# Rescheduling of the finish and prepare jobs inside each image step, with the token hand-over between pipeline stages reorganised

A Trainium2 kernel in raw Bass, reviewed for correctness before it was run.

## The reference

~~~python
import numpy as np
import jax
import jax.numpy as jnp
def _softmax(x, axis=-1):
    return jax.nn.softmax(x, axis=axis)
def _gelu(x):
    return jax.nn.gelu(x, approximate=True)
def _silu(x):
    return jax.nn.silu(x)
def _sigmoid(x):
    return jax.nn.sigmoid(x)
def _layernorm(x, axis=-1, eps=1e-5):
    m = jnp.mean(x, axis=axis, keepdims=True)
    v = jnp.var(x, axis=axis, keepdims=True)
    return (x - m) / jnp.sqrt(v + eps)
def _scatter_add(tgt, idx, src, axis=0):
    return tgt.at[idx].add(src)
def _segment_sum(src, seg, n):
    return jax.ops.segment_sum(src, seg, n)
kernel_name = 'mk_conv_attn_hybrid_d2_conv_nchw128_bec5f7'
def setup_inputs(seed: int = 0):
    np.random.seed(seed)
    _w = jnp.asarray
    def _rec_inputs():
        import jax
        import jax.numpy as jnp
        _gk = jax.random.key(seed)
        x = -0.0002928 + 1 * jax.random.normal(jax.random.fold_in(_gk, 1), (32, 128, 32, 32), jnp.float32)
        return x
    x = _rec_inputs()
    def _L0_conv_setup():
        import jax, jax.numpy as jnp
        import numpy as np
        PAD = 1
        key = jax.random.key(seed)
        k1, k2, k3 = jax.random.split(key, 3)
        N, C, F, H, W, HH, WW = (32, 128, 128, 32, 32, 3, 3)
        x = jax.random.normal(k1, (N, C, H, W), dtype=jnp.float32)
        weight = jax.random.normal(k2, (F, C, HH, WW), dtype=jnp.float32) * 0.05
        bias = jax.random.normal(k3, (F,), dtype=jnp.float32) * 0.05
        return {'x': x, 'weight': weight, 'bias': bias}
    _L0_conv_all = _L0_conv_setup()
    _L0_conv_in = {k: v for k, v in _L0_conv_all.items() if k in ('weight', 'bias', )}
    del _L0_conv_all
    def _L1_attn_setup():
        import jax, jax.numpy as jnp
        import numpy as np
        B, S, H, D = (8, 1024, 16, 8)
        E, FFN = (H * D, 512)
        NQ_FFN = 8
        EPS = 1e-05
        def _qz_ring(phi):
            c = jnp.cos(phi)
            P = jnp.cumprod(c, axis=-1)
            z0 = jnp.prod(c[..., 1:], axis=-1, keepdims=True)
            return jnp.concatenate([z0, P[..., 1:]], axis=-1)
        def _ln(v, g, b):
            mu = jnp.mean(v, axis=-1, keepdims=True)
            var = jnp.mean((v - mu) ** 2, axis=-1, keepdims=True)
            return (v - mu) * jax.lax.rsqrt(var + EPS) * g + b
        key = jax.random.key(seed)
        ks = jax.random.split(key, 8)
        inp = {'x': jax.random.normal(ks[0], (B, S, E), jnp.float32), 'rx_theta': jax.random.normal(ks[1], (D,), jnp.float32), 'ry_theta': jax.random.normal(ks[2], (NQ_FFN,), jnp.float32), 'w_comb': jax.random.normal(ks[3], (E, E), jnp.float32) / np.sqrt(E), 'b_comb': jnp.zeros((E,), jnp.float32), 'w1': jax.random.normal(ks[4], (FFN, NQ_FFN), jnp.float32) / np.sqrt(NQ_FFN), 'b1': jnp.zeros((FFN,), jnp.float32), 'w2': jax.random.normal(ks[5], (E, FFN), jnp.float32) / np.sqrt(FFN), 'b2': jnp.zeros((E,), jnp.float32), 'g1': jnp.ones((E,), jnp.float32), 'beta1': jnp.zeros((E,), jnp.float32), 'g2': jnp.ones((E,), jnp.float32), 'beta2': jnp.zeros((E,), jnp.float32)}
        return inp
    _L1_attn_all = _L1_attn_setup()
    _L1_attn_in = {k: v for k, v in _L1_attn_all.items() if k in ('rx_theta', 'ry_theta', 'w_comb', 'b_comb', 'w1', 'b1', 'w2', 'b2', 'g1', 'beta1', 'g2', 'beta2', )}
    del _L1_attn_all
    def _L1_ffn_setup():
        import jax, jax.numpy as jnp
        import numpy as np
        B, N, D, C, E, K = (8, 8192, 128, 128, 8, 2)
        key = jax.random.key(seed)
        k0, k1, k2 = jax.random.split(key, 3)
        x = jax.random.normal(k0, (B, N, D), dtype=jnp.float32)
        router_w = jax.random.normal(k1, (D, E), dtype=jnp.float32) * 0.05
        router_b = jnp.zeros((E,), dtype=jnp.float32)
        expert_w = jax.random.normal(k2, (E, D, C), dtype=jnp.float32) * (1.0 / np.sqrt(D))
        expert_b = jnp.zeros((E, C), dtype=jnp.float32)
        return {'x': x, 'router_w': router_w, 'router_b': router_b, 'expert_w': expert_w, 'expert_b': expert_b}
    _L1_ffn_all = _L1_ffn_setup()
    _L1_ffn_in = {k: v for k, v in _L1_ffn_all.items() if k in ('router_w', 'router_b', 'expert_w', 'expert_b', )}
    del _L1_ffn_all
    return {
        "x": x,
        "L0_conv_weight": _L0_conv_in["weight"],
        "L0_conv_bias": _L0_conv_in["bias"],
        "L1_attn_rx_theta": _L1_attn_in["rx_theta"],
        "L1_attn_ry_theta": _L1_attn_in["ry_theta"],
        "L1_attn_w_comb": _L1_attn_in["w_comb"],
        "L1_attn_b_comb": _L1_attn_in["b_comb"],
        "L1_attn_w1": _L1_attn_in["w1"],
        "L1_attn_b1": _L1_attn_in["b1"],
        "L1_attn_w2": _L1_attn_in["w2"],
        "L1_attn_b2": _L1_attn_in["b2"],
        "L1_attn_g1": _L1_attn_in["g1"],
        "L1_attn_beta1": _L1_attn_in["beta1"],
        "L1_attn_g2": _L1_attn_in["g2"],
        "L1_attn_beta2": _L1_attn_in["beta2"],
        "L1_ffn_router_w": _L1_ffn_in["router_w"],
        "L1_ffn_router_b": _L1_ffn_in["router_b"],
        "L1_ffn_expert_w": _L1_ffn_in["expert_w"],
        "L1_ffn_expert_b": _L1_ffn_in["expert_b"],
    }
def reference(x, L0_conv_weight, L0_conv_bias, L1_attn_rx_theta, L1_attn_ry_theta, L1_attn_w_comb, L1_attn_b_comb, L1_attn_w1, L1_attn_b1, L1_attn_w2, L1_attn_b2, L1_attn_g1, L1_attn_beta1, L1_attn_g2, L1_attn_beta2, L1_ffn_router_w, L1_ffn_router_b, L1_ffn_expert_w, L1_ffn_expert_b):
    import jax
    import jax.numpy as jnp
    def _L0_conv_ref(x, weight, bias):
        import jax, jax.numpy as jnp
        import numpy as np
        PAD = 1
        N, C, H, W = x.shape
        F, _, HH, WW = weight.shape
        pad = PAD
        out_H = H - HH + 1 + 2 * pad
        out_W = W - WW + 1 + 2 * pad
        HHH = max(out_H, HH)
        WWW = max(out_W, WW)
        init_H = H + 2 * pad + HHH - 1
        init_W = W + 2 * pad + WWW - 1
        xp = jnp.pad(x, ((0, 0), (0, 0), (pad, init_H - pad - H), (pad, init_W - pad - W)))
        wp = jnp.pad(weight, ((0, 0), (0, 0), (0, init_H - HH), (0, init_W - WW)))
        xf = jnp.fft.rfft2(xp)
        wf = jnp.fft.rfft2(wp)
        of = jnp.einsum('nchw,fchw->nfhw', xf, jnp.conj(wf))
        out = jnp.fft.irfft2(of, s=(init_H, init_W))[..., :out_H, :out_W]
        return out + bias[None, :, None, None]
    def _L1_attn_ref(x, rx_theta, ry_theta, w_comb, b_comb, w1, b1, w2, b2, g1, beta1, g2, beta2):
        import jax, jax.numpy as jnp
        import numpy as np
        B, S, H, D = (8, 1024, 16, 8)
        E, FFN = (H * D, 512)
        NQ_FFN = 8
        EPS = 1e-05
        def _qz_ring(phi):
            c = jnp.cos(phi)
            P = jnp.cumprod(c, axis=-1)
            z0 = jnp.prod(c[..., 1:], axis=-1, keepdims=True)
            return jnp.concatenate([z0, P[..., 1:]], axis=-1)
        def _ln(v, g, b):
            mu = jnp.mean(v, axis=-1, keepdims=True)
            var = jnp.mean((v - mu) ** 2, axis=-1, keepdims=True)
            return (v - mu) * jax.lax.rsqrt(var + EPS) * g + b
        Bs, Ss, Es = x.shape
        heads = x.reshape(Bs, Ss, H, D)
        qkv = _qz_ring(heads + rx_theta)
        q = jnp.transpose(qkv, (0, 2, 1, 3))
        scores = jnp.einsum('bhsd,bhtd->bhst', q, q) / np.sqrt(D)
        attn = jax.nn.softmax(scores, axis=-1)
        ctx = jnp.einsum('bhst,bhtd->bhsd', attn, q)
        ctx = jnp.transpose(ctx, (0, 2, 1, 3)).reshape(Bs, Ss, Es)
        attn_out = ctx @ w_comb.T + b_comb
        x1 = _ln(x + attn_out, g1, beta1)
        zf = jnp.cos(x1[..., :NQ_FFN]) * jnp.cos(ry_theta)
        h = jax.nn.relu(zf @ w1.T + b1)
        ffn_out = h @ w2.T + b2
        return _ln(x1 + ffn_out, g2, beta2)
    def _L1_ffn_ref(x, router_w, router_b, expert_w, expert_b):
        import jax, jax.numpy as jnp
        import numpy as np
        B, N, D, C, E, K = (8, 8192, 128, 128, 8, 2)
        router_probs = jax.nn.softmax(x @ router_w + router_b, axis=-1)
        top_p, top_i = jax.lax.top_k(router_probs, K)
        top_p = top_p / jnp.sum(top_p, axis=-1, keepdims=True)
        expert_out = jnp.einsum('bnd,edc->bnec', x, expert_w) + expert_b
        gathered = jnp.take_along_axis(expert_out, top_i[..., None], axis=2)
        return jnp.einsum('bnk,bnkc->bnc', top_p, gathered)
    def _gn(v, G=32, eps=1e-5):
        B_, C_, H_, W_ = v.shape
        g = v.reshape(B_, G, C_ // G, H_, W_)
        m = jnp.mean(g, axis=(2, 3, 4), keepdims=True)
        s = jnp.var(g, axis=(2, 3, 4), keepdims=True)
        return ((g - m) / jnp.sqrt(s + eps)).reshape(v.shape)
    def _ln_c(v, eps=1e-6):
        m = jnp.mean(v, axis=1, keepdims=True)
        s = jnp.var(v, axis=1, keepdims=True)
        return (v - m) / jnp.sqrt(s + eps)
    def _ln_t(v, eps=1e-5):
        m = jnp.mean(v, axis=-1, keepdims=True)
        s = jnp.var(v, axis=-1, keepdims=True)
        return (v - m) / jnp.sqrt(s + eps)
    def _to_tokens(v):
        B_, C_, H_, W_ = v.shape
        return v.reshape(B_, C_, H_ * W_).transpose(0, 2, 1)
    def _from_tokens(t, like):
        B_, C_, H_, W_ = like.shape
        return t.transpose(0, 2, 1).reshape(B_, C_, H_, W_)
    x = x + _L0_conv_ref(_gn(x), L0_conv_weight, L0_conv_bias)
    t = _to_tokens(x)
    t = t + _L1_attn_ref(_ln_t(t), L1_attn_rx_theta, L1_attn_ry_theta, L1_attn_w_comb, L1_attn_b_comb, L1_attn_w1, L1_attn_b1, L1_attn_w2, L1_attn_b2, L1_attn_g1, L1_attn_beta1, L1_attn_g2, L1_attn_beta2)
    t = t + _L1_ffn_ref(_ln_t(t), L1_ffn_router_w, L1_ffn_router_b, L1_ffn_expert_w, L1_ffn_expert_b)
    x = _from_tokens(t, x)
    return x
_drawn_inputs = setup_inputs
def setup_inputs(seed=0):
    import zlib
    import numpy as np
    out = dict(_drawn_inputs(seed))
    spreads = {'L1_attn_b_comb': (0.0, 0.1),
     'L1_attn_b1': (0.0, 0.1),
     'L1_attn_b2': (0.0, 0.1),
     'L1_attn_g1': (1.0, 0.2),
     'L1_attn_beta1': (0.0, 0.1),
     'L1_attn_g2': (1.0, 0.2),
     'L1_attn_beta2': (0.0, 0.1),
     'L1_ffn_router_b': (0.0, 0.1),
     'L1_ffn_expert_b': (0.0, 0.336)}
    factors = {}
    for name, (base, spread) in spreads.items():
        noise = np.random.default_rng([zlib.crc32(name.encode()), seed]).standard_normal(out[name].shape)
        drawn = base * np.exp(spread * noise) if base else spread * noise
        out[name] = jnp.asarray(drawn.astype(out[name].dtype))
    for name, factor in factors.items():
        out[name] = (out[name] * factor).astype(out[name].dtype)
    return out
~~~

## The kernel before

This version passed the check below.

Parts that the change does not touch are left out, as marked.

~~~python
import math
from contextlib import ExitStack
import numpy as np
import concourse.bass as bass
from concourse import mybir
F32 = mybir.dt.float32
F16 = mybir.dt.float16
BF16 = mybir.dt.bfloat16
ALU = mybir.AluOpType
ACT = mybir.ActivationFunctionType
AX = mybir.AxisListType
IMAGES, C, SIDE, TOKENS = 32, 128, 32, 1024
PADDED = SIDE + 2
GROUP_CHANNELS = 4
BLOCKS = TOKENS // 128
HALF = TOKENS // 2
HEADS, D = 16, 8
QUADS = HEADS // 4
FEATURES, HIDDEN, CHUNKS = 8, 512, 4
PARTS = 3
STACK = PARTS * PARTS * FEATURES
EXPERTS, CHOSEN = 8, 2
GROUPS = QUADS * 2 * BLOCKS
PAIRS = 2 * GROUPS
RING = 4
STRIP = 32
SPLIT = 1024.0
SCORE_SCALE = 1.0 / (math.sqrt(D) * SPLIT * SPLIT)
ROUND = 1.5 * 2.0 ** 23
TURN_HI = 6.28125
TURN_LO = 2.0 * math.pi - 6.28125
HALF_SINE = (0.7071067781556869, -0.029462767169504807, 0.00036827228376790403,
             -2.1886103953064436e-06, 7.195782692868076e-09)
EPS = 1e-5
def schedule():
    jobs = [(2, "attend", "key", 3, v) for v in range(2)]
    jobs += [(i, "finish", "context", i, 0) for i in range(BLOCKS)]
    jobs += [(3, "prepare", "mean", 0, 0), (5, "prepare", "spread", 0, 0)]
    jobs += [(8, "finish", "turn_context", i, 0) for i in range(2)]
    jobs += [(9, "finish", "combine", i, 0) for i in range(2)]
    jobs += [(10 + (3 * i + j) // 2, "prepare", "conv", i, j) for i in range(2) for j in range(3)]
    jobs += [(13, "prepare", "tokens", i, 0) for i in range(2)]
    jobs += [(25, "finish", "features", 0, 0)]
    jobs += [(26 + 2 * i + j // 2, "finish", "hidden", i, j) for i in range(2) for j in range(CHUNKS)]
    jobs += [(30 + i, "finish", "project", i, 0) for i in range(2)]
    jobs += [(33, "prepare", "key", 0, v) for v in range(2)]
    jobs += [(34, "prepare", "key", 1, v) for v in range(2)]
    jobs += [(40, "finish", "turn_tokens", i, 0) for i in range(2)]
    jobs += [(41, "finish", "route", i, 0) for i in range(2)]
    jobs += [(45, "finish", "turn_gates", 0, 0)]
    jobs += [(46, "finish", "expert_bias", i, 0) for i in range(2)]
    jobs += [(49, "prepare", "key", 2, v) for v in range(2)]
    jobs += [(47 + 2 * i + j, "finish", "expert", i, j) for i in range(BLOCKS) for j in range(2)]
    jobs += [(63, "finish", "image", i, 0) for i in range(2)]
    return sorted(jobs, key=lambda job: job[0])
JOBS = schedule()
LAST_TAPS = 2
def numbered(stages):
    out, number = [], 0
    for group, stage, kind, i, j in JOBS:
        if stage in stages:
            out.append((group, kind, i, j, number))
            number += not (kind == "conv" and j < LAST_TAPS)
    return out, number
STEADY = ("attend", "prepare", "finish")
def stages_of(b):
    if not isinstance(b, int):
        return STEADY
    return (("attend",) if 0 <= b < IMAGES else ()) + (("prepare",) if b + 1 < IMAGES else ()) \
        + (("finish",) if b >= 1 else ())
def before(b, count):
    if isinstance(b, int):
        return sum(count(stages_of(s)) for s in range(-1, b))
    first = count(stages_of(-1)) + count(stages_of(0))
    return (b - 1) * count(STEADY) + first
def conv_hybrid(nc, x, conv_w, conv_b, group_mean, identity, theta, ry, w_comb, b_comb, w1, b1, w2, b2,
                g1, beta1, g2, beta2, router_w, router_b, expert_w, expert_b, earlier, out):
    ctx = ExitStack()
    with ctx:
        def sb(name, shape, dtype=F32):
            return ctx.enter_context(nc.sbuf_tensor(name, shape, dtype))
        def sem(name):
            return ctx.enter_context(nc.semaphore(name))
# ... lines 84 to 91 left out
        w_combine = sb("w_combine", [C, C])
        bias_combine = sb("bias_combine", [128, C])
        w_hidden = sb("w_hidden", [STACK, HIDDEN], BF16)
        bias_hidden = sb("bias_hidden", [128, CHUNKS])
        w_project = sb("w_project", [128, CHUNKS, C])
        bias_project = sb("bias_project", [128, C])
        gain1 = sb("gain1", [128, C])
        offset1 = sb("offset1", [128, C])
        gain2 = sb("gain2", [128, C])
        offset2 = sb("offset2", [128, C])
        w_router = sb("w_router", [C, EXPERTS])
        bias_router = sb("bias_router", [128, EXPERTS])
# ... lines 104 to 114 left out
        layer0 = sb("layer0", [C, TOKENS])
        tokens_new = sb("tokens_new", [128, BLOCKS, C])
        normed_new = sb("normed_new", [128, BLOCKS, C])
        scratch = sb("scratch", [128, CHUNKS, TOKENS])
        angle, turns = (scratch[:, n, :].rearrange("p (a c) -> p a c", a=BLOCKS) for n in range(2))
        cosine = scratch[:, 2, :].rearrange("p (a c) -> p a c", a=BLOCKS)
# ... lines 121 to 127 left out
        sums = sb("sums", [128, QUADS, TOKENS])
        tokens_mid = sb("tokens_mid", [128, BLOCKS, C])
        tokens_old = sb("tokens_old", [128, BLOCKS, C])
        normed_old = sb("normed_old", [128, BLOCKS, C])
        weight_inv = sb("weight_inv", [128, 2, HEADS])
        context = sb("context", [128, BLOCKS, C])
# ... lines 134 to 144 left out
        feature_t = sb("feature_t", [STACK, TOKENS], BF16)
        hidden = scratch
        w_hidden_rest = scratch[0:FEATURES, 0, :].rearrange("p (a f) -> p a f", a=2)
        w_hidden_part = scratch[0:FEATURES, 1:3, :].rearrange("p a f -> p (a f)").bitcast(BF16) \
            [:, 0:PARTS * HIDDEN].rearrange("p (a f) -> p a f", a=PARTS)
        projected = attended
        normed2 = sb("normed2", [128, BLOCKS, C])
        x2 = sb("x2", [128, BLOCKS, C])
        normed3, normed3_t = context, context_t
# ... lines 154 to 172 left out
        scores = [ctx.enter_context(nc.psum_tensor(f"scores{n}", [128, 2 * HALF], F32)) for n in range(2)]
        sums_acc = ctx.enter_context(nc.psum_tensor("sums_acc", [128, 2, HALF], F32))
        bank = [ctx.enter_context(nc.psum_tensor(f"bank{n}", [128, HALF], F32)) for n in range(2)]
# ... lines 176 to 211 left out
        FILLS = 8
        def everywhere(row):
            return row[:, :].unsqueeze(1).broadcast_to([128, BLOCKS, row.shape[1]])
        def finishes(b):
            return before(b, lambda stages: int("finish" in stages))
        def job_counter(b):
# ... lines 218 to 220 left out
            return jobs, base, where
        def wait(engine, semaphore, value):
            if not isinstance(value, int) or value > 0:
                engine.wait_ge(semaphore, value)
# ... lines 225 to 233 left out
        def _(sp):
# ... lines 235 to 240 left out
            def step(b):
                stages = stages_of(b)
                jobs, base, where = job_counter(b)
                if "prepare" in stages:
                    wait(sp, normed_ready, b + 1)
                    sp.dma_start(image[:], x[b + 1, :, :]).then_inc(image_loaded, 16)
                if "finish" in stages:
                    wait(sp, job_taken, base + where["image", 1, 0] + 1)
                    sp.dma_start(out[b - 1, :, :], image_out[:]).then_inc(image_stored, 16)
            steps(sp, step)
            sp.wait_ge(image_stored, 16 * IMAGES)
        @block.tensor
        def _(pe):
            pe.wait_ge(weights_loaded, 16 * len(loads))
            pe.wait_ge(filled, FILLS)
            pe.wait_ge(w_hidden_stacked, 16 * PARTS * PARTS)
            def score_pair(b, group, pair):
                quad, half, blk = group // 16, group // 8 % 2, group % 8
                wait(pe, probs_ready, b * PAIRS + 2 * group + pair - 1)
                for n in range(2):
                    head = 2 * pair + n
# ... lines 262 to 267 left out
            def first_scores(b):
                pe.wait_ge(head_ready, b * QUADS + 1)
                score_pair(b, 0, 0)
                score_pair(b, 0, 1)
            def sum_group(b, group):
                quad, half, blk = group // 16, group // 8 % 2, group % 8
                unit = 2 * quad + half
                if blk == 0:
                    wait(pe, sums_saved, b * 2 * QUADS + unit - 1)
                pe.wait_ge(probs_ready, b * PAIRS + 2 * group + 2)
                for head in range(4):
                    pair = 2 * group + head // 2
                    last = nc.tensor.matmul(sums_acc[STRIP * head:STRIP * (head + 1), half, :],
                                            values[:, blk, 4 * quad + head, :],
                                            probs[:, pair % RING, (head % 2) * HALF:(head % 2 + 1) * HALF],
                                            start=(blk == 0), stop=(blk == BLOCKS - 1))
                last.then_inc(probs_used, 1)
            def job(b, base, where, kind, i, j, number):
# ... lines 286 to 288 left out
                if kind != "conv" or j == 0:
                    wait(pe, job_taken, base + number - 1)
                if kind == "mean":
                    pe.wait_ge(moments_ready, b + 2)
# ... lines 293 to 296 left out
                elif kind == "conv":
                    if j == 0:
                        pe.wait_ge(padded_ready, b + 2)
                    for tap in range(3 * j, 3 * j + 3):
                        row = i * SIDE // 2 + tap // 3
                        last = nc.tensor.matmul(to[:, :], w_conv[:, tap, :],
                                                padded[:, row:row + SIDE // 2, tap % 3:tap % 3 + SIDE],
                                                start=(tap == 0), stop=(tap == 8))
                elif kind in ("tokens", "turn_context", "turn_tokens", "image"):
                    if kind == "tokens":
                        taken("conv", i, LAST_TAPS)
                    elif kind == "turn_context":
                        taken("context", 4 * i + 3, 0)
                    elif kind == "turn_tokens":
                        pe.wait_ge(normed3_ready, finishes(b) + 1)
                    else:
                        taken("expert", 4 * i + 3, 1)
                    source = {"turn_context": context, "turn_tokens": normed3, "image": mixed}
                    for n in range(4):
                        blk = 4 * i + n
                        piece = layer0[:, 128 * blk:128 * (blk + 1)] if kind == "tokens" else source[kind][:, blk, :]
                        last = nc.tensor.transpose(to[:, 128 * n:128 * (n + 1)], piece, ident[:])
                elif kind == "key":
                    of_next = 0 if i == QUADS - 1 else 1
                    pe.wait_ge(halves_ready, b + 1 + of_next)
# ... lines 322 to 331 left out
                elif kind == "combine":
                    taken("turn_context", i, 0)
                    for n in range(4):
                        last = nc.tensor.matmul(to[:, 128 * n:128 * (n + 1)],
                                                context_t[:, 128 * (4 * i + n):128 * (4 * i + n + 1)],
                                                w_combine[:], start=True, stop=True)
                elif kind == "features":
                    pe.wait_ge(feature_ready, finishes(b) + 1)
                    for blk in range(BLOCKS):
                        last = nc.tensor.transpose(to[0:STACK, :].bitcast(BF16)[:, 128 * blk:128 * (blk + 1)],
                                                   feature_stack[:, blk, :, :, :].rearrange("p a b f -> p (a b f)"),
                                                   ident_bf16[:])
                elif kind == "turn_gates":
                    pe.wait_ge(gates_ready, finishes(b) + 1)
                    last = nc.tensor.transpose(to[:, 0:128], gates_wide[:].rearrange("p z a e -> p (z a e)"), ident[:])
                elif kind == "hidden":
                    taken("features", 0, 0)
                    last = nc.tensor.matmul(to[:, :], w_hidden[:, 128 * j:128 * (j + 1)],
                                            feature_t[:, i * HALF:(i + 1) * HALF], start=True, stop=True)
                elif kind == "project":
                    taken("hidden", i, CHUNKS - 1)
                    for n in range(4):
                        at = 128 * (4 * i + n)
                        for chunk in range(CHUNKS):
                            last = nc.tensor.matmul(to[:, 128 * n:128 * (n + 1)], hidden[:, chunk, at:at + 128],
                                                    w_project[:, chunk, :],
                                                    start=(chunk == 0), stop=(chunk == CHUNKS - 1))
                elif kind == "route":
                    taken("turn_tokens", i, 0)
                    for n in range(4):
                        last = nc.tensor.matmul(to[:, EXPERTS * n:EXPERTS * (n + 1)],
                                                normed3_t[:, 128 * (4 * i + n):128 * (4 * i + n + 1)],
                                                w_router[:], start=True, stop=True)
                elif kind == "expert_bias":
                    taken("turn_gates", 0, 0)
                    last = nc.tensor.matmul(to[:, :], gates_t[:],
                                            bias_expert[:, 4 * i:4 * i + 4, :].rearrange("p a c -> p (a c)"),
                                            start=True, stop=True)
                elif kind == "expert":
                    last = nc.tensor.matmul(to[:, :], normed3_t[:, 128 * i:128 * (i + 1)],
                                            w_expert[:, j * HALF:(j + 1) * HALF], start=True, stop=True)
                if kind != "conv" or j == LAST_TAPS:
                    last.then_inc(job_ready, 1)
            def step(b):
                stages = stages_of(b)
                jobs, base, where = job_counter(b)
                for group in range(GROUPS):
                    if "attend" in stages:
                        if group + 1 < GROUPS:
                            if (group + 1) % 16 == 0:
                                pe.wait_ge(head_ready, b * QUADS + (group + 1) // 16 + 1)
                            score_pair(b, group + 1, 0)
                            score_pair(b, group + 1, 1)
                        sum_group(b, group)
                    for at, kind, i, j, number in jobs:
                        if at == group:
                            job(b, base, where, kind, i, j, number)
                if "prepare" in stages:
                    first_scores(b + 1)
            steps(pe, step)
        @block.scalar
        def _(act):
            def gate_exponentials(b):
                act.wait_ge(below_ready, finishes(b) + 1)
                nc.scalar.activation(weight[:], below[:], ACT.Exp).then_inc(weight_ready, 1)
            def step(b):
                stages = stages_of(b)
                for pair in range(PAIRS):
                    if "attend" in stages:
                        act.wait_ge(scores_ready, b * PAIRS + pair + 1)
                        if pair % 2 == 0:
                            wait(act, probs_used, b * GROUPS + pair // 2 - RING // 2 + 1)
                        nc.scalar.activation(probs[:, pair % RING, :], scores[pair % 2][:, :], ACT.Exp,
                                             scale=SCORE_SCALE).then_inc(probs_ready, 1)
                    if pair == 2 * 43 and "finish" in stages:
                        gate_exponentials(b)
            steps(act, step)
        @block.gpsimd
        def _(pool):
            nc.gpsimd.memset(minus_half[:], -0.5).then_inc(filled, 1)
            nc.gpsimd.memset(eps[:], EPS).then_inc(filled, 1)
            nc.gpsimd.memset(padded[:], 0.0).then_inc(filled, 1)
            pool.wait_ge(filled, FILLS)
            pool.wait_ge(weights_loaded, 16 * len(loads))
            done = [0]
            def link(instruction):
                instruction.then_inc(pool_step, 1)
                done[0] += 1
                pool.wait_ge(pool_step, done[0])
            def layer_rstd(b, n):
                base = before(b, lambda stages: ("prepare" in stages) + 3 * ("finish" in stages))
                pool.wait_ge(stats_ready, base + n + 1)
                link(nc.gpsimd.tensor_tensor(variance[:], token_stats[:, :, 1], eps[:], ALU.add))
                nc.gpsimd.tensor_tensor(rstd[:], variance[:], minus_half[:], ALU.pow).then_inc(rstd_ready, 1)
            def step(b):
                stages = stages_of(b)
                jobs, base, where = job_counter(b)
                done[0] = 0
                n = 0
                if "prepare" in stages:
                    pool.wait_ge(job_taken, base + where["spread", 0, 0] + 1)
                    link(nc.gpsimd.tensor_tensor(group_rstd[:, 0:1], group_stats[:, 3:4], eps[:, 0:1], ALU.add))
                    nc.gpsimd.tensor_tensor(group_rstd[:, 1:2], group_rstd[:, 0:1], minus_half[:, 0:1],
                                            ALU.pow).then_inc(group_rstd_ready, 1)
                if "finish" in stages:
                    layer_rstd(b, n)
                    n += 1
                    link(nc.gpsimd.tensor_tensor(tokens_old[:], tokens_mid[:], everywhere(offset2), ALU.add))
                if "attend" in stages:
                    wait(pool, normed_ready, b + 1)
                    nc.gpsimd.tensor_tensor(normed_old[:], normed_new[:], everywhere(bias_combine), ALU.add)
                    nc.gpsimd.tensor_copy(tokens_mid[:], tokens_new[:]).then_inc(moved_on, 1)
                if "finish" in stages:
                    pool.wait_ge(normed1_ready, finishes(b) + 1)
                    link(nc.gpsimd.tensor_tensor(normed1[:], normed1[:], everywhere(gain1), ALU.mult))
                    nc.gpsimd.tensor_tensor(x1[:], normed1[:], everywhere(offset1), ALU.add).then_inc(x1_ready, 1)
                    pool.wait_ge(x1_ready, finishes(b) + 1)
                    nc.gpsimd.tensor_tensor(x1_bias[:], x1[:], everywhere(bias_project),
                                            ALU.add).then_inc(x1_bias_ready, 1)
                if "prepare" in stages:
                    layer_rstd(b, n)
                    n += 1
                if "finish" in stages:
                    layer_rstd(b, n)
                    n += 1
                    pool.wait_ge(normed2_ready, finishes(b) + 1)
                    link(nc.gpsimd.tensor_tensor(normed2[:], normed2[:], everywhere(gain2), ALU.mult))
                    nc.gpsimd.tensor_tensor(x2[:], normed2[:], tokens_old[:], ALU.add).then_inc(x2_ready, 1)
                    layer_rstd(b, n)
                pool.sem_clear(pool_step)
            steps(pool, step)
        @block.vector
        def _(dve):
            done = [0]
            def link(instruction):
                instruction.then_inc(vector_step, 1)
                done[0] += 1
                dve.wait_ge(vector_step, done[0])
            def reduce_angle(w, turn):
                link(nc.vector.tensor_scalar(turn, w, 1.0 / (2.0 * math.pi), ROUND, ALU.mult, ALU.add))
                link(nc.vector.tensor_scalar(turn, turn, ROUND, None, ALU.subtract))
                link(nc.vector.scalar_tensor_tensor(w, turn, -TURN_HI, w, ALU.mult, ALU.add))
                return nc.vector.scalar_tensor_tensor(w, turn, -TURN_LO, w, ALU.mult, ALU.add)
            def half_sine(w, square, to):
                link(nc.vector.tensor_tensor(square, w, w, ALU.mult))
                link(nc.vector.tensor_scalar(to, square, HALF_SINE[-1], None, ALU.mult))
                for coefficient in HALF_SINE[-2:0:-1]:
                    link(nc.vector.scalar_tensor_tensor(to, to, coefficient, square, ALU.add, ALU.mult))
            def from_half_sine(w, square, to):
                link(nc.vector.scalar_tensor_tensor(w, to, HALF_SINE[0], w, ALU.add, ALU.mult))
                link(nc.vector.tensor_tensor(square, w, w, ALU.mult))
                return nc.vector.tensor_scalar(to, square, -1.0, 1.0, ALU.mult, ALU.add)
            def split(whole, parts, rest):
                link(nc.vector.tensor_copy(parts[0], whole))
# ... lines 486 to 491 left out
            nc.vector.memset(values[:, :, :, D:D + 1], 1.0).then_inc(filled, 1)
            dve.wait_ge(weights_loaded, 16 * len(loads))
            nc.vector.tensor_copy(ident16[:], ident[:]).then_inc(filled, 1)
            nc.vector.tensor_copy(ident_bf16[:], ident[:]).then_inc(filled, 1)
# ... lines 496 to 500 left out
            cos_ry = ry_angle[:, 2, :]
            dve.wait_ge(filled, FILLS)
            dve.wait_ge(w_hidden_stacked, 16 * PARTS * PARTS)
            dve.sem_clear(vector_step)
            def channel_moments(b):
                dve.wait_ge(image_loaded, 16 * (b + 2))
                nc.vector.bn_stats(pixel_stats[:, 0, :], image[:, 0:HALF])
                link(nc.vector.bn_stats(pixel_stats[:, 1, :], image[:, HALF:TOKENS]))
                nc.vector.bn_aggr(channel_stats[:], pixel_stats[:].rearrange("p a s -> p (a s)")).then_inc(moments_ready, 1)
            def normalise_image(b):
                dve.wait_ge(group_rstd_ready, b + 2)
                nc.vector.tensor_scalar(padded[:, 1:SIDE + 1, 1:SIDE + 1],
                                        image[:].rearrange("p (r c) -> p r c", c=SIDE),
                                        group_stats[:, 0:1], group_rstd[:, 1:2],
                                        ALU.subtract, ALU.mult).then_inc(padded_ready, 1)
            def layer_norm(b, n, source, target):
                base = before(b, lambda stages: ("prepare" in stages) + 3 * ("finish" in stages))
                for blk in range(BLOCKS - 1):
                    nc.vector.bn_stats(block_stats[:, blk, :], source[:, blk, :])
# ... lines 520 to 522 left out
                last.then_inc(stats_ready, 1)
                dve.wait_ge(rstd_ready, base + n + 1)
                for blk in range(BLOCKS):
                    last = nc.vector.tensor_scalar(target[:, blk, :], source[:, blk, :], token_stats[:, blk, 0:1],
# ... lines 527 to 556 left out
            def pick_experts(b):
# ... lines 558 to 566 left out
                link(nc.vector.tensor_tensor(tied[:], tied[:], is_earlier[:].unsqueeze(1).broadcast_to(all_pairs),
                                             ALU.mult))
                link(nc.vector.tensor_tensor(ahead_of[:], ahead_of[:], tied[:], ALU.add))
                link(nc.vector.tensor_reduce(rank[:], ahead_of[:], axis=AX.X, op=ALU.add))
                dve.wait_ge(weight_ready, finishes(b) + 1)
                link(nc.vector.scalar_tensor_tensor(chosen[:], rank[:], float(CHOSEN), weight[:], ALU.is_lt, ALU.mult))
                link(nc.vector.tensor_reduce(chosen_sum[:], chosen[:], axis=AX.X, op=ALU.add))
                link(nc.vector.reciprocal(chosen_inv[:], chosen_sum[:]))
                nc.vector.tensor_tensor(gates, chosen[:], chosen_inv[:].unsqueeze(2).broadcast_to(gate_shape),
                                        ALU.mult).then_inc(gates_ready, 1)
            def save_sums(b, unit):
                quad, half = unit // 2, unit % 2
                dve.wait_ge(probs_used, b * GROUPS + BLOCKS * (unit + 1))
                nc.vector.tensor_copy(sums[:, quad, half * HALF:(half + 1) * HALF],
                                      sums_acc[:, half, :]).then_inc(sums_saved, 1)
            def take(b, base, stages, kind, i, j, number):
# ... lines 583 to 588 left out
                def taken_by_self():
                    dve.wait_ge(job_taken, base + number + 1)
                dve.wait_ge(job_ready, base + number + 1)
                if kind == "mean":
                    taken(nc.vector.tensor_copy(group_stats[:, 0:1], frm[:, 0:1]))
                    taken_by_self()
                    link(nc.vector.tensor_tensor(group_stats[:, 1:2], channel_stats[:, 0:1], group_stats[:, 0:1],
                                                 ALU.subtract))
                    nc.vector.scalar_tensor_tensor(group_stats[:, 2:3], group_stats[:, 1:2], group_stats[:, 1:2],
                                                   channel_stats[:, 1:2], ALU.mult, ALU.add).then_inc(deviation_ready, 1)
                elif kind == "spread":
                    taken(nc.vector.tensor_copy(group_stats[:, 3:4], frm[:, 0:1]))
                    normalise_image(b)
                elif kind == "conv":
                    taken(nc.vector.scalar_tensor_tensor(layer0[:, columns], frm[:, :], bias_conv[:, 0:1],
                                                         image[:, columns], ALU.add, ALU.add))
                elif kind == "tokens":
                    if i == 0:
                        wait(dve, moved_on, b + 1)
                    taken(nc.vector.tensor_copy(tokens_new[:, blocks, :], by_token))
                    if i == 1:
                        taken_by_self()
                        layer_norm(b, int("finish" in stages), tokens_new, normed_new).then_inc(normed_ready, 1)
                elif kind == "key":
                    taken(nc.vector.tensor_copy((queries if j else keys)[:, i, :], frm[:, :].bitcast(F16)))
                    if j == 1:
                        nc.vector.tensor_copy(values[:, :, 4 * i:4 * i + 4, 0:D],
                                              product[:].rearrange("p (a h) d -> p a h d", a=BLOCKS)
                                              [:, :, 4 * i:4 * i + 4, :]).then_inc(head_ready, 1)
                elif kind == "context":
                    by_head = frm[:, :].rearrange("p (h s) -> p h s", s=STRIP)
                    link(nc.vector.reciprocal(weight_inv[:, i % 2, :], by_head[:, :, D]))
                    taken(nc.vector.tensor_tensor(context[:, i, :].rearrange("p (h d) -> p h d", d=D),
                                                  by_head[:, :, 0:D],
                                                  weight_inv[:, i % 2, :].unsqueeze(2).broadcast_to([128, HEADS, D]),
                                                  ALU.mult))
                elif kind == "turn_context":
                    taken(nc.vector.tensor_copy(context_t[:, columns], frm[:, :]))
                elif kind == "combine":
                    taken(nc.vector.tensor_tensor(attended[:, blocks, :], by_token, normed_old[:, blocks, :], ALU.add))
                    if i == 1:
                        taken_by_self()
                        layer_norm(b, 0, attended, normed1).then_inc(normed1_ready, 1)
                elif kind == "features":
                    taken(nc.vector.tensor_copy(feature_t[:], frm[0:STACK, :].bitcast(BF16)))
                elif kind == "hidden":
                    taken(nc.vector.tensor_scalar(hidden[:, j, columns], frm[:, :], bias_hidden[:, j:j + 1], 0.0,
                                                  ALU.add, ALU.max))
                elif kind == "project":
                    if i == 0:
                        dve.wait_ge(x1_bias_ready, finishes(b) + 1)
                    taken(nc.vector.tensor_tensor(projected[:, blocks, :], by_token, x1_bias[:, blocks, :], ALU.add))
                    if i == 1:
                        taken_by_self()
                        layer_norm(b, 1 + int("prepare" in stages), projected, normed2).then_inc(normed2_ready, 1)
                elif kind == "turn_tokens":
                    taken(nc.vector.tensor_copy(normed3_t[:, columns], frm[:, :]))
                elif kind == "route":
                    taken(nc.vector.tensor_tensor(
                        logits[:, blocks, :], frm[:, 0:4 * EXPERTS].rearrange("p (a e) -> p a e", a=4),
                        bias_router[:].unsqueeze(1).broadcast_to([128, 4, EXPERTS]), ALU.add))
                    if i == 1:
                        taken_by_self()
                        pick_experts(b)
                elif kind == "turn_gates":
                    taken(nc.vector.tensor_copy(gates_t[:], frm[0:BLOCKS * EXPERTS, 0:128]))
                elif kind == "expert_bias":
                    taken(nc.vector.tensor_tensor(mixed[:, blocks, :], by_token, x2[:, blocks, :], ALU.add))
                    if i == 1:
                        taken_by_self()
                elif kind == "expert":
                    for n in range(4):
                        expert = 4 * j + n
                        last = nc.vector.scalar_tensor_tensor(mixed[:, i, :], frm[:, 128 * n:128 * (n + 1)],
                                                              gates[:, i, expert:expert + 1], mixed[:, i, :],
                                                              ALU.mult, ALU.add)
                        if n < 3:
                            link(last)
                    taken(last)
                    taken_by_self()
                elif kind == "image":
                    if i == 0:
                        wait(dve, image_stored, 16 * finishes(b))
                    taken(nc.vector.tensor_copy(image_out[:, columns], frm[:, :]))
            def step(b):
                stages = stages_of(b)
                jobs, base, where = job_counter(b)
                done[0] = 0
                for group in range(GROUPS):
                    if group % 8 == 0 and group and "attend" in stages:
                        save_sums(b, group // 8 - 1)
                    if group == 2 and "prepare" in stages:
                        channel_moments(b)
                    if "prepare" in stages:
                        if group == 15:
                            dve.wait_ge(normed_ready, b + 2)
                            link(nc.vector.tensor_tensor(angle, normed_new[:], everywhere(shift), ALU.add))
                            link(reduce_angle(angle, turns))
                        if group == 18:
                            half_sine(angle, turns, cosine)
                        if group == 20:
                            link(from_half_sine(angle, turns, cosine))
                        if group == 21:
                            cosine_products()
                        if group == 23:
                            split_products()
                    if "finish" in stages:
                        if group == 16:
                            dve.wait_ge(x1_ready, finishes(b) + 1)
                            link(nc.vector.tensor_copy(feature_angle[:], x1[:, :, 0:FEATURES]))
                            link(reduce_angle(feature_angle[:], feature_turns[:]))
                            half_sine(feature_angle[:], feature_turns[:], feature_cos[:])
                            link(from_half_sine(feature_angle[:], feature_turns[:], feature_cos[:]))
                            stack_features()
                        if group == 36:
                            dve.wait_ge(x2_ready, finishes(b) + 1)
                            layer_norm(b, 2 + int("prepare" in stages), x2, normed3).then_inc(normed3_ready, 1)
                    for at, kind, i, j, number in jobs:
                        if at == group and (kind != "conv" or j == LAST_TAPS):
                            take(b, base, stages, kind, i, j, number)
                if "attend" in stages:
                    save_sums(b, 2 * QUADS - 1)
                dve.sem_clear(vector_step)
            steps(dve, step)
def kernel(x, L0_conv_weight, L0_conv_bias, L1_attn_rx_theta, L1_attn_ry_theta, L1_attn_w_comb, L1_attn_b_comb,
           L1_attn_w1, L1_attn_b1, L1_attn_w2, L1_attn_b2, L1_attn_g1, L1_attn_beta1, L1_attn_g2, L1_attn_beta2,
           L1_ffn_router_w, L1_ffn_router_b, L1_ffn_expert_w, L1_ffn_expert_b):
    import concourse.bacc as bacc
    from concourse.bass_utils import run_bass_kernel_spmd
    def rows(row, times=1):
        return np.tile(np.asarray(row)[None, :], (128, times))
    bias_blocks = np.zeros((BLOCKS, EXPERTS, BLOCKS, C), np.float32)
    for blk in range(BLOCKS):
        bias_blocks[blk, :, blk, :] = np.asarray(L1_ffn_expert_b)
    laid_out = {
# ... lines 724 to 733 left out
        "w1": np.asarray(L1_attn_w1).T,
        "b1": np.asarray(L1_attn_b1).reshape(CHUNKS, 128).T,
        "w2": np.asarray(L1_attn_w2).reshape(C, CHUNKS, 128).transpose(2, 1, 0),
        "b2": rows(L1_attn_b2),
        "g1": rows(L1_attn_g1),
# ... lines 739 to 745 left out
        "earlier": np.tile(np.tril(np.ones((EXPERTS, EXPERTS), np.float32), -1)[None], (128, 1, 1)),
# ... lines 747 to 749 left out
    for name, array in laid_out.items():
        array = np.ascontiguousarray(array)
        arrays[f"in_{name}"] = array
        args.append(nc.dram_tensor(f"in_{name}", array.shape, mybir.dt.from_np(array.dtype), kind="ExternalInput").ap())
    out = nc.dram_tensor("out_image", (IMAGES, C, TOKENS), F32, kind="ExternalOutput").ap()
# ... lines 755 to 758 left out
~~~

## The change

The change moves the feed-forward and expert work of the previous image earlier in each step and spreads the expert jobs over the later groups. The layer norm, angle, cosine and key work of the next image moves later, so the vector engine's load is more even across the 64 groups. GpSimd now computes `x1` and `x1_bias` before its slack work. The copy of `tokens_new` into `tokens_mid` moves to the vector engine, just before the next image's tokens overwrite `tokens_new`.

~~~diff
--- before.py
+++ after.py
@@ -38,20 +38,18 @@
     jobs += [(3, "prepare", "mean", 0, 0), (5, "prepare", "spread", 0, 0)]
     jobs += [(8, "finish", "turn_context", i, 0) for i in range(2)]
     jobs += [(9, "finish", "combine", i, 0) for i in range(2)]
     jobs += [(10 + (3 * i + j) // 2, "prepare", "conv", i, j) for i in range(2) for j in range(3)]
-    jobs += [(13, "prepare", "tokens", i, 0) for i in range(2)]
-    jobs += [(25, "finish", "features", 0, 0)]
-    jobs += [(26 + 2 * i + j // 2, "finish", "hidden", i, j) for i in range(2) for j in range(CHUNKS)]
-    jobs += [(30 + i, "finish", "project", i, 0) for i in range(2)]
-    jobs += [(33, "prepare", "key", 0, v) for v in range(2)]
-    jobs += [(34, "prepare", "key", 1, v) for v in range(2)]
-    jobs += [(40, "finish", "turn_tokens", i, 0) for i in range(2)]
-    jobs += [(41, "finish", "route", i, 0) for i in range(2)]
-    jobs += [(45, "finish", "turn_gates", 0, 0)]
-    jobs += [(46, "finish", "expert_bias", i, 0) for i in range(2)]
-    jobs += [(49, "prepare", "key", 2, v) for v in range(2)]
-    jobs += [(47 + 2 * i + j, "finish", "expert", i, j) for i in range(BLOCKS) for j in range(2)]
+    jobs += [(17, "finish", "features", 0, 0)]
+    jobs += [(17, "prepare", "tokens", i, 0) for i in range(2)]
+    jobs += [(18 + 2 * i + j // 2, "finish", "hidden", i, j) for i in range(2) for j in range(CHUNKS)]
+    jobs += [(22 + i, "finish", "project", i, 0) for i in range(2)]
+    jobs += [(32, "finish", "turn_tokens", i, 0) for i in range(2)]
+    jobs += [(33, "finish", "route", i, 0) for i in range(2)]
+    jobs += [(37, "finish", "turn_gates", 0, 0)]
+    jobs += [(38, "finish", "expert_bias", i, 0) for i in range(2)]
+    jobs += [(39 + 3 * (2 * i + j) // 2, "finish", "expert", i, j) for i in range(BLOCKS) for j in range(2)]
+    jobs += [(56 + h, "prepare", "key", h, v) for h in range(3) for v in range(2)]
     jobs += [(63, "finish", "image", i, 0) for i in range(2)]
     return sorted(jobs, key=lambda job: job[0])
 JOBS = schedule()
 LAST_TAPS = 2
@@ -402,9 +400,9 @@
                         if pair % 2 == 0:
                             wait(act, probs_used, b * GROUPS + pair // 2 - RING // 2 + 1)
                         nc.scalar.activation(probs[:, pair % RING, :], scores[pair % 2][:, :], ACT.Exp,
                                              scale=SCORE_SCALE).then_inc(probs_ready, 1)
-                    if pair == 2 * 43 and "finish" in stages:
+                    if pair == 2 * 35 and "finish" in stages:
                         gate_exponentials(b)
             steps(act, step)
         @block.gpsimd
         def _(pool):
@@ -435,26 +433,26 @@
                                             ALU.pow).then_inc(group_rstd_ready, 1)
                 if "finish" in stages:
                     layer_rstd(b, n)
                     n += 1
-                    link(nc.gpsimd.tensor_tensor(tokens_old[:], tokens_mid[:], everywhere(offset2), ALU.add))
-                if "attend" in stages:
-                    wait(pool, normed_ready, b + 1)
-                    nc.gpsimd.tensor_tensor(normed_old[:], normed_new[:], everywhere(bias_combine), ALU.add)
-                    nc.gpsimd.tensor_copy(tokens_mid[:], tokens_new[:]).then_inc(moved_on, 1)
-                if "finish" in stages:
                     pool.wait_ge(normed1_ready, finishes(b) + 1)
                     link(nc.gpsimd.tensor_tensor(normed1[:], normed1[:], everywhere(gain1), ALU.mult))
                     nc.gpsimd.tensor_tensor(x1[:], normed1[:], everywhere(offset1), ALU.add).then_inc(x1_ready, 1)
                     pool.wait_ge(x1_ready, finishes(b) + 1)
                     nc.gpsimd.tensor_tensor(x1_bias[:], x1[:], everywhere(bias_project),
                                             ALU.add).then_inc(x1_bias_ready, 1)
+                    nc.gpsimd.tensor_tensor(tokens_old[:], tokens_mid[:], everywhere(offset2), ALU.add)
+                if "attend" in stages:
+                    wait(pool, normed_ready, b + 1)
+                    nc.gpsimd.tensor_tensor(normed_old[:], normed_new[:], everywhere(bias_combine),
+                                            ALU.add).then_inc(moved_on, 1)
+                if "finish" in stages:
+                    layer_rstd(b, n)
+                    n += 1
                 if "prepare" in stages:
                     layer_rstd(b, n)
                     n += 1
                 if "finish" in stages:
-                    layer_rstd(b, n)
-                    n += 1
                     pool.wait_ge(normed2_ready, finishes(b) + 1)
                     link(nc.gpsimd.tensor_tensor(normed2[:], normed2[:], everywhere(gain2), ALU.mult))
                     nc.gpsimd.tensor_tensor(x2[:], normed2[:], tokens_old[:], ALU.add).then_inc(x2_ready, 1)
                     layer_rstd(b, n)
@@ -603,13 +601,14 @@
                     taken(nc.vector.scalar_tensor_tensor(layer0[:, columns], frm[:, :], bias_conv[:, 0:1],
                                                          image[:, columns], ALU.add, ALU.add))
                 elif kind == "tokens":
                     if i == 0:
-                        wait(dve, moved_on, b + 1)
+                        if "attend" in stages:
+                            dve.wait_ge(moved_on, b + 1)
+                            nc.vector.tensor_copy(tokens_mid[:], tokens_new[:])
                     taken(nc.vector.tensor_copy(tokens_new[:, blocks, :], by_token))
                     if i == 1:
                         taken_by_self()
-                        layer_norm(b, int("finish" in stages), tokens_new, normed_new).then_inc(normed_ready, 1)
                 elif kind == "key":
                     taken(nc.vector.tensor_copy((queries if j else keys)[:, i, :], frm[:, :].bitcast(F16)))
                     if j == 1:
                         nc.vector.tensor_copy(values[:, :, 4 * i:4 * i + 4, 0:D],
@@ -639,9 +638,9 @@
                         dve.wait_ge(x1_bias_ready, finishes(b) + 1)
                     taken(nc.vector.tensor_tensor(projected[:, blocks, :], by_token, x1_bias[:, blocks, :], ALU.add))
                     if i == 1:
                         taken_by_self()
-                        layer_norm(b, 1 + int("prepare" in stages), projected, normed2).then_inc(normed2_ready, 1)
+                        layer_norm(b, 1, projected, normed2).then_inc(normed2_ready, 1)
                 elif kind == "turn_tokens":
                     taken(nc.vector.tensor_copy(normed3_t[:, columns], frm[:, :]))
                 elif kind == "route":
                     taken(nc.vector.tensor_tensor(
@@ -679,29 +678,31 @@
                         save_sums(b, group // 8 - 1)
                     if group == 2 and "prepare" in stages:
                         channel_moments(b)
                     if "prepare" in stages:
-                        if group == 15:
+                        if group == 26:
+                            layer_norm(b, 2 * int("finish" in stages), tokens_new, normed_new).then_inc(normed_ready, 1)
+                        if group == 40:
                             dve.wait_ge(normed_ready, b + 2)
                             link(nc.vector.tensor_tensor(angle, normed_new[:], everywhere(shift), ALU.add))
                             link(reduce_angle(angle, turns))
-                        if group == 18:
+                        if group == 43:
                             half_sine(angle, turns, cosine)
-                        if group == 20:
+                        if group == 46:
                             link(from_half_sine(angle, turns, cosine))
-                        if group == 21:
+                        if group == 48:
                             cosine_products()
-                        if group == 23:
+                        if group == 51:
                             split_products()
                     if "finish" in stages:
-                        if group == 16:
+                        if group == 14:
                             dve.wait_ge(x1_ready, finishes(b) + 1)
                             link(nc.vector.tensor_copy(feature_angle[:], x1[:, :, 0:FEATURES]))
                             link(reduce_angle(feature_angle[:], feature_turns[:]))
                             half_sine(feature_angle[:], feature_turns[:], feature_cos[:])
                             link(from_half_sine(feature_angle[:], feature_turns[:], feature_cos[:]))
                             stack_features()
-                        if group == 36:
+                        if group == 29:
                             dve.wait_ge(x2_ready, finishes(b) + 1)
                             layer_norm(b, 2 + int("prepare" in stages), x2, normed3).then_inc(normed3_ready, 1)
                     for at, kind, i, j, number in jobs:
                         if at == group and (kind != "conv" or j == LAST_TAPS):
~~~

## The check

The check is the build for the chip, then a run in the instruction-level simulator with its race detector on. The run must end, and the outputs must be finite and agree with the reference within bounds. The ways it can end:

A. it passes
B. a data race: two accesses to the same memory (SBUF, PSUM or DRAM) that nothing orders, a PSUM bank conflict among them
C. a semaphore race: a wait that different increments can meet, or an increment or clear that is not ordered with a wait and can change what the wait sees
D. deadlock or hang: instructions wait on each other for ever, whether the build finds the cycle, the simulator stops, or the run times out
E. NaN or inf turns up in an output or on the way
F. wrong values: finite, but they differ from the reference by more than the check allows
G. a read of memory that was never written or still holds another tile's data, or an access out of bounds
H. the build refuses the kernel: no space, an operand or instruction that the hardware rules do not allow, or a check of the builder such as low-precision accumulation
I. the chip stops the program with an error

## The review, before the run

**Job numbering and banks.** The counted jobs are still 2 attend, 12 prepare and 48 finish, all even. The three tap jobs of each conv half share one number, and groups 10 to 12 hold nothing else, so no other job takes that number. `39 + 3 * (2 * i + j) // 2` gives 39, 40, 42 … 61, after `expert_bias` at 38 and before `image` at 63. Safe.

**Layer-norm counters.** In a steady step DVE runs n=0 (combine, 9), 1 (project, 23), 2 (tokens, 26), 3 (x2, 29). Pool calls `layer_rstd` in the same order. Step 0 uses n=0 only; steps 31 and 32 use 0, 1, 2. Counts match.

**Scratch sharing.** `hidden` is written at 18–21 and read by project at 22–23. DVE has taken project's `job_ready` before angle work starts at 40. Keys already read their halves after `hidden` was written in the old order, so the halves and `product` cannot live in scratch. Safe.

**Keys.** Keys 0–2 run at 56–58, after quads 0–2 finish at group 47. `split_products` at 51 precedes them. `first_scores(b + 1)` needs `head_ready` at 4(b+1)+1, which key 0 supplies. Safe.

**Deadlock.** ACT's gate at pair 70 waits for route at group 33. PE at group 33 needs at most 68 probability pairs, and ACT has issued 71. DVE's `moved_on` wait at 17 needs only Pool work fed by group 9. `x2_ready` at 29 needs statistics from 23 and 26. No cycle.

**normed_old and normed_new.** Pool writes `normed_old` after `stats_ready` from combine, so the old value has been read. DVE rewrites `normed_new` at 26, after `moved_on`. In step 31, project's `rstd_ready` orders `normed_old` before step 32 reads it. `tokens_old` is no longer linked, but the linked `variance` instruction follows it before `x2` reads it.

**tokens_mid: least trusted.** Pool used to run `tensor_copy(tokens_mid[:], tokens_new[:])` under `if "attend" in stages`, so it ran in steps 0 to 31. The copy now sits inside `elif kind == "tokens"`, and that job belongs to stage "prepare". `stages_of` grants prepare only when `b + 1 < IMAGES`, so tokens jobs exist only in steps -1 to 30. The inner `if "attend" in stages` leaves the copy running in steps 0 to 30.

- Step 30: `tokens_mid` receives image 30, then `tokens_new` receives image 31.
- Step 31 (attend, finish): there is no tokens job, so no copy. Pool uses `tokens_mid` for image 30, correctly.
- Step 32 (finish image 31): Pool computes `tokens_old = tokens_mid + offset2`, and `tokens_mid` still holds image 30.

`x2` for image 31 is then its own normalised FFN output plus the residual tokens of image 30. That feeds normed3, the router, the experts and the output. Nothing stalls, since `moved_on` merely goes unwaited in step 31. Everything stays finite and initialised. The last of 32 images gets a residual of order one from a different image, far outside any tolerance. No other line in the diff copies `tokens_new` in the final attend step.

**Second doubt.** DVE issues `tensor_copy(tokens_mid[:], tokens_new[:])` and then writes `tokens_new[:, blocks, :]` with no `link` between. This is a same-engine write after read. The Trainium skill's VectorE page reports stale data for same-engine read-after-write; this is the other direction, on an in-order engine. A strict detector might still flag it, in step 0, before any comparison. The old Pool code did link its read of `tokens_mid` before overwriting it, and `weight_inv` is double-buffered, which leaves real weight on that outcome. The Pool read of `tokens_mid` itself is ordered before the DVE write by `moved_on` on a later Pool instruction.

A 3%, B 29%, C 2%, D 3%, E 1%, F 60%, G 1%, H 1%, I 0%

Forecast: F

## The result

The version failed with a data race.

~~~text
RaceCondition: Single-core race (core 0)
WRITE(tokens_new) without proper synchronization with prior op READ(tokens_new) which is DVE instruction #115, but this WRITE is only synchronized with DVE instructions through #112.
Prior Instruction I-5380 : DVE TensorCopy wait:S[moved_on]>=1 out=[dt.float32@tokens_mid_set:[[1024, 128], [1, 1024]]] in=[dt.float32@tokens_new_set:[[1024, 128], [1, 1024]]] 
Current Instruction I-5381 : DVE TensorCopy out=[dt.float32@tokens_new_set:[[1024, 128], [1, 512]]] in=[dt.float32@bank0_set:[[512, 128], [1, 512]]]  update:S[job_taken]++1
~~~

## The repair

A later version passed the same check. Against the failing version:

~~~diff
--- before.py
+++ after.py
@@ -595,22 +595,18 @@
                     nc.vector.scalar_tensor_tensor(group_stats[:, 2:3], group_stats[:, 1:2], group_stats[:, 1:2],
                                                    channel_stats[:, 1:2], ALU.mult, ALU.add).then_inc(deviation_ready, 1)
                 elif kind == "spread":
                     taken(nc.vector.tensor_copy(group_stats[:, 3:4], frm[:, 0:1]))
                     normalise_image(b)
                 elif kind == "conv":
                     taken(nc.vector.scalar_tensor_tensor(layer0[:, columns], frm[:, :], bias_conv[:, 0:1],
                                                          image[:, columns], ALU.add, ALU.add))
                 elif kind == "tokens":
-                    if i == 0:
-                        if "attend" in stages:
-                            dve.wait_ge(moved_on, b + 1)
-                            nc.vector.tensor_copy(tokens_mid[:], tokens_new[:])
                     taken(nc.vector.tensor_copy(tokens_new[:, blocks, :], by_token))
                     if i == 1:
                         taken_by_self()
                 elif kind == "key":
                     taken(nc.vector.tensor_copy((queries if j else keys)[:, i, :], frm[:, :].bitcast(F16)))
                     if j == 1:
                         nc.vector.tensor_copy(values[:, :, 4 * i:4 * i + 4, 0:D],
                                               product[:].rearrange("p (a h) d -> p a h d", a=BLOCKS)
                                               [:, :, 4 * i:4 * i + 4, :]).then_inc(head_ready, 1)
@@ -672,18 +668,21 @@
             def step(b):
                 stages = stages_of(b)
                 jobs, base, where = job_counter(b)
                 done[0] = 0
                 for group in range(GROUPS):
                     if group % 8 == 0 and group and "attend" in stages:
                         save_sums(b, group // 8 - 1)
                     if group == 2 and "prepare" in stages:
                         channel_moments(b)
+                    if "attend" in stages and group == 16:
+                        dve.wait_ge(moved_on, b + 1)
+                        link(nc.vector.tensor_copy(tokens_mid[:], tokens_new[:]))
                     if "prepare" in stages:
                         if group == 26:
                             layer_norm(b, 2 * int("finish" in stages), tokens_new, normed_new).then_inc(normed_ready, 1)
                         if group == 40:
                             dve.wait_ge(normed_ready, b + 2)
                             link(nc.vector.tensor_tensor(angle, normed_new[:], everywhere(shift), ALU.add))
                             link(reduce_angle(angle, turns))
                         if group == 43:
                             half_sine(angle, turns, cosine)
~~~

## Which parts matter

Each of these was run through the same check:

- only the part of the repair at lines 604 to 607 (from `if i == 0:`) of the failing version: read memory that it had not written, or went out of bounds ("RuntimeError: Attempt to read data for sbuf tensor tokens_mid (id: 49) accessed memory that's uninitialized")
- only the part of the repair at lines 681 to 681 (from `if "prepare" in stages:`) of the failing version: failed with a data race, as before

## Why

The fault lies in the new `tokens` branch of the vector engine's `take`:

`dve.wait_ge(moved_on, b + 1)`
`nc.vector.tensor_copy(tokens_mid[:], tokens_new[:])`
`taken(nc.vector.tensor_copy(tokens_new[:, blocks, :], by_token))`

The second line reads all of `tokens_new`, and the third overwrites half of it. The read carries no increment, and DVE waits on nothing between the two. DVE's `job_ready` wait comes at the top of `take`, and the `moved_on` wait precedes the copy. Neither can tell the write that the copy has finished.

The message names this pair. I-5380 copies `tokens_new` to `tokens_mid` after `S[moved_on]>=1`. The wait is for `b + 1`, so this is step 0, the first step with attend. I-5381 writes 512 elements per partition of `tokens_new` from `bank0`, which is the first `tokens` job. The copy is DVE instruction #115, and the write is known to follow DVE only through #112. The detector therefore does not accept DVE's program order as ordering a write after a read.

Before the change the copy ran on Pool and carried `.then_inc(moved_on, 1)`. DVE waited for that before its write, so the semaphore covered the read of `tokens_new`. The change moved the increment to the `normed_old` add, which does not touch `tokens_new`, and moved the copy to DVE without an increment of its own. `moved_on` now protects `tokens_mid` and `normed_new`, and nothing orders the copy's read of `tokens_new` before the write.

The repair has two parts, and each was run alone.

- Removing the four lines from `if i == 0:` alone failed with an uninitialised read of `tokens_mid`. Those lines held its only writer.
- Adding the group-16 copy alone failed with a data race as before, because the unlinked copy at group 17 was still there.

Both parts are needed. In the full repair, `link(nc.vector.tensor_copy(tokens_mid[:], tokens_new[:]))` increments `vector_step` and makes DVE wait for it. The copy is therefore complete before the group-17 jobs write `tokens_new`. This is real ordering, so it cures the race and does not merely silence the check. The ordering comes from `link` and its wait. Placing the copy at group 16 only keeps it ahead of the `tokens` jobs.

The repair also changes when the copy runs. Under `if "attend" in stages and group == 16` it runs in steps 0 to 31. In the failing version it ran only where a `tokens` job exists together with attend, which is steps 0 to 30. Image 31 would then have been finished in step 32 from a `tokens_mid` that held image 30. This is a second fault by reading of the code. The race stopped the run in step 0, so no run shows wrong values from it.

Wrapping the copy in `link` where it stood would be the smallest cure of the race alone (not run). By the code it would leave the fault of the last image in place.

## On a chip

Nothing shown settles whether the chip would corrupt `tokens_mid` here. The Trainium skill's VectorE page measures stale data for a same-engine read after write without a semaphore, but gives no measurement for this write after read. The missing copy in step 31 would, by the code alone, give wrong values for the last image on a chip too.

## The review in hindsight

The review named the failing pair as its "Second doubt" and said the detector might flag it "in step 0, before any comparison". It still put 29% on B and 60% on F.

The step that went wrong is "this is the other direction, on an in-order engine". It let program order count as possible ordering, although the check runs a race detector.

The kernel held evidence against that, and the review cited some of it. The old Pool code wrapped `nc.gpsimd.tensor_tensor(tokens_old[:], tokens_mid[:], everywhere(offset2), ALU.add)` in `link`, with a later Pool copy overwriting `tokens_mid`. Nothing in between read `tokens_old`, so the link served a same-engine write after read. The change dropped that link exactly when the `tokens_mid` write left Pool. The new DVE pair has the same shape and no link.

The review had the order of the two faults right: the wrong residual shows only when outputs are compared, after all steps have run, while the race stands in step 0. The weight it gave to the detector flagging the pair was too low.

The finding about image 31 is sound as a reading of the code, and the repair's `attend` condition agrees with it. No run isolates it.

## What to carry to other kernels

When an operation moves to another engine, list every buffer that its old increment protected, and check that each still has a wait between its last read and its next write. A semaphore that keeps its name may now sit on an instruction that does not touch the buffer. This race detector does not accept program order between two compute instructions on the vector engine as ordering a write after a read, so look for an increment on the earlier instruction, or on a later compute instruction of that engine, and a wait for it before the overwriting one, or for an explicit drain between the two. When two faults are found, settle first the one that the run meets first.
